# A change to a kernel

A Trainium2 kernel in Tile. Each change is traced through the code before it is run; then its result is given, and at the end why.

## The inputs

From the reference program:

~~~python
kernel_name = 'mk_macaron_d1_jaxref_r8_ac37a9'
_drawn_inputs = setup_inputs
def setup_inputs(seed: int=0):
    np.random.seed(seed)
    _w = jnp.asarray
    def _L0_attn_setup():
        import jax, jax.numpy as jnp
        import numpy as np
        D_MODEL = 128
        NUM_HEADS = 16
        D_K = D_MODEL // NUM_HEADS
        BATCH, SEQ = (2, 256)
        key = jax.random.key(seed)
        k = jax.random.split(key, 5)
        std = np.sqrt(2.0 / (D_MODEL + D_MODEL)).astype(np.float32)
        return {'x': jax.random.normal(k[0], (BATCH, SEQ, D_MODEL), dtype=jnp.float32), 'WQ': jax.random.normal(k[1], (D_MODEL, D_MODEL), dtype=jnp.float32) * std, 'WK': jax.random.normal(k[2], (D_MODEL, D_MODEL), dtype=jnp.float32) * std, 'WV': jax.random.normal(k[3], (D_MODEL, D_MODEL), dtype=jnp.float32) * std, 'WO': jax.random.normal(k[4], (D_MODEL, D_MODEL), dtype=jnp.float32) * std}
    _L0_attn_in = _L0_attn_setup()
    def _L0_ffn_setup():
        import jax, jax.numpy as jnp
        import numpy as np
        B, T, D, H, E, TOPK = (2, 256, 128, 256, 8, 2)
        key = jax.random.key(seed)
        ks = jax.random.split(key, 5)
        s_in = 1.0 / np.sqrt(D)
        s_hid = 1.0 / np.sqrt(H)
        return {'x': jax.random.normal(ks[0], (B, T, D), dtype=jnp.float32), 'gate_w': jax.random.normal(ks[1], (E, D), dtype=jnp.float32) * s_in, 'w1': jax.random.normal(ks[2], (E, H, D), dtype=jnp.float32) * s_in, 'w2': jax.random.normal(ks[3], (E, D, H), dtype=jnp.float32) * s_hid, 'w3': jax.random.normal(ks[4], (E, H, D), dtype=jnp.float32) * s_in}
    _L0_ffn_in = _L0_ffn_setup()
    _d = {'L0_attn_x': _L0_attn_in['x'], 'L0_attn_WQ': _L0_attn_in['WQ'], 'L0_attn_WK': _L0_attn_in['WK'], 'L0_attn_WV': _L0_attn_in['WV'], 'L0_attn_WO': _L0_attn_in['WO'], 'L0_ffn_gate_w': _L0_ffn_in['gate_w'], 'L0_ffn_w1': _L0_ffn_in['w1'], 'L0_ffn_w2': _L0_ffn_in['w2'], 'L0_ffn_w3': _L0_ffn_in['w3']}
    _x0 = _d['L0_attn_x']
    _d['L0_attn_x'] = jax.random.normal(jax.random.fold_in(jax.random.key(seed), 1), (16, 256, 128), dtype=_x0.dtype)
    del _x0
    return _d
def setup_inputs(seed=0):
    import zlib
    import numpy as np
    out = dict(_drawn_inputs(seed))
    spreads = {}
    factors = {}
    for name, (base, spread) in spreads.items():
        noise = np.random.default_rng([zlib.crc32(name.encode()), seed]).standard_normal(out[name].shape)
        drawn = base * np.exp(spread * noise) if base else spread * noise
        out[name] = jnp.asarray(drawn.astype(out[name].dtype))
    for name, factor in factors.items():
        out[name] = (out[name] * factor).astype(out[name].dtype)
    return out
~~~

## The kernel

This version passes the check below. Parts that the changes do not touch are left out, as marked.

~~~python
import itertools
from contextlib import ExitStack
from types import SimpleNamespace
import concourse.bass as bass
import concourse.tile as tile
from concourse import mybir
from concourse.bass import ts
from concourse.masks import make_identity
from concourse._compat import with_exitstack
FP = mybir.dt.float32
BF = mybir.dt.bfloat16
I32 = mybir.dt.int32
AF = mybir.ActivationFunctionType
ALU = mybir.AluOpType
AX = mybir.AxisListType
PSUM = bass.MemoryType.PSUM
P = 128
NB, SEQ, D = 16, 256, 128
NH, DK = 16, 8
NE, NHID = 8, 256
NHC = NHID // P
NG = NH // 4
SET = (0, 0, 0, 1)
FROM = ((0,) * 4, (DK,) * 4, (2 * DK,) * 4, (0, 0, DK, DK))
TOP = (24, 25, 26, 27)
BLK = 512
NBLK = NB * SEQ // BLK
TPB = BLK // P
NT = NB * SEQ // P
EPS = 1e-5
HT = NT // 2
JG = 3
NJG = 13
class InTurn:
    def __init__(self, *pools):
        self.pools = itertools.cycle(pools)
    def tile(self, *args, **kwargs):
        return next(self.pools).tile(*args, **kwargs)
class Part:
    def __init__(self, first, blocks, scratch):
        self.first, self.blocks = first, blocks
        self.ht = blocks * TPB
        self.nj = 2 * self.ht + NE - 1
        self.ng = -(-self.nj // JG)
        self.x, self.y = scratch
MASKED = -1e30
@with_exitstack
def macaron_kernel(
    ctx: ExitStack,
    tc: tile.TileContext,
    x: bass.AP,
    wq: bass.AP,
    wk: bass.AP,
    wv: bass.AP,
    wo: bass.AP,
    gate_w: bass.AP,
    w1: bass.AP,
    w3: bass.AP,
    w2: bass.AP,
    out: bass.AP,
):
    nc = tc.nc
    const = ctx.enter_context(tc.tile_pool(name="const", bufs=1))
    xpool = ctx.enter_context(tc.tile_pool(name="xpool", bufs=1))
    tpool = ctx.enter_context(tc.tile_pool(name="tpool", bufs=2))
    work = ctx.enter_context(tc.tile_pool(name="work", bufs=2))
    small = ctx.enter_context(tc.tile_pool(name="small", bufs=6))
    beginning = ExitStack()
    beginning.enter_context(
        tc.manual_schedule(
            engines={
                mybir.EngineType.PE,
                mybir.EngineType.Pool,
                mybir.EngineType.DVE,
                mybir.EngineType.Activation,
            }
        )
    )
    xs = []
    for t in range(NBLK):
        xs.append(xpool.tile([P, TPB, D], FP, tag=f"x{t}", name=f"x{t}"))
    def load_x(*blocks):
        for t in blocks:
            nc.sync.dma_start(
                out=xs[t], in_=x[ts(t, BLK), :].rearrange("(c p) d -> p c d", p=P)
            )
    def scratch(name, blocks):
        rows = Part(0, blocks, (None, None)).nj * P
        return tuple(tc.dram_tile([rows, D], FP, name=f"{name}_{s}") for s in "xy")
    places = [scratch(f"rows{i}", n) for i, n in enumerate((1, 3, 4))]
    ZW = 16
    zeros = const.tile([P, ZW * D], FP)
    nc.vector.memset(zeros, 0.0)
    def clear(i, queue=nc.sync):
        rows = places[i][0].rearrange("(p c) d -> p (c d)", p=P)
        n = rows.shape[1]
        for at in range(0, n, ZW * D):
            w = min(ZW * D, n - at)
            queue.dma_start(out=rows[:, at : at + w], in_=zeros[:, 0:w])
    gw_sb = const.tile([D, NE], FP)
    nc.scalar.dma_start(out=gw_sb, in_=gate_w)
    load_x(0, 1)
    clear(0)
    load_x(2, 3)
    w13_sb = const.tile([D, NE, 2, NHID], FP)
    w2_sb = const.tile([P, NHC, NE, D], FP)
    w13_f = w13_sb.rearrange("d e w h -> d (e w h)")
    w2_f = w2_sb.rearrange("p c e d -> p (c e d)")
    for n, w in enumerate((w1, w3)):
        nc.sync.dma_start(out=w13_sb[:, :, n, :], in_=w.rearrange("d (e h) -> d e h", h=NHID))
    nc.sync.dma_start(out=w2_sb, in_=w2)
    clear(1)
    load_x(4, 5, 6, 7)
    wq_in = const.tile([D, NG, 4, 32], FP)
    wk_in = const.tile([D, NG, 4, 32], FP)
    wv_sb = const.tile([D, D], FP)
    wo_sb = const.tile([D, D], FP)
    nc.sync.dma_start(out=wq_in.rearrange("d g i c -> d (g i c)"), in_=wq)
    nc.sync.dma_start(out=wk_in.rearrange("d g i c -> d (g i c)"), in_=wk)
    nc.sync.dma_start(out=wv_sb, in_=wv)
    nc.sync.dma_start(out=wo_sb, in_=wo)
    ident = const.tile([P, P], FP)
    make_identity(nc, ident)
    neg_half = const.tile([P, TPB], FP)
    nc.gpsimd.memset(neg_half, -0.5)
    rank = const.tile([P, HT, NE], FP)
    for e in range(NE):
        nc.gpsimd.memset(rank[:, :, e], float(NE - e))
    ones_b = const.tile([P, P], BF)
    nc.vector.memset(ones_b, 1.0)
    before_f = const.tile([P, P], FP)
    nc.gpsimd.memset(before_f, 1.0)
    nc.gpsimd.affine_select(
        out=before_f,
        in_=before_f,
        compare_op=ALU.is_gt,
        fill=0.0,
        base=0,
# ... lines 139 to 141 left out
    before_b = const.tile([P, P], BF)
    nc.vector.tensor_scalar(before_b, before_f, -1.0, None, ALU.add)
    zero8 = const.tile([P, NE], FP)
    nc.vector.memset(zero8, 0.0)
    goes_on = {}
    for blocks in (1, 3, 4):
        n = blocks * TPB
        go = const.tile([P, NE, n], FP, tag=f"goes_on{n}", name=f"goes_on{n}")
        nc.gpsimd.memset(go.rearrange("p e t -> p (e t)"), 1.0)
        nc.gpsimd.memset(go[:, :, 0], 0.0)
        goes_on[n] = go.rearrange("p e t -> p (e t)")
    jgrid_i = const.tile([1, NJG * 4, NE], I32)
    nc.gpsimd.iota(
        jgrid_i, pattern=[[JG, NJG], [1, 4], [0, NE]], base=0, channel_multiplier=0
    )
    jgrid = const.tile([1, NJG * 4, NE], FP)
    nc.vector.tensor_copy(jgrid, jgrid_i)
    logits = const.tile([P, NT, NE], FP)
    placed, mpads, tops, vaugs = [], [], [], []
    def cleared(shape, tag):
        t = const.tile(shape, FP, tag=tag, name=tag)
        names = " ".join("abcd"[: len(shape) - 1])
        nc.scalar.copy(t.rearrange(f"p {names} -> p ({names})"), zeros[:, 0:1024])
        return t
    def value_columns(i):
        vaugs.append(cleared([P, 2, NH, 32], f"vaug{i}"))
    def value_ones(i):
        va = vaugs[i]
        va6 = va.rearrange("p k (j m i) c -> p (k j) m i c", j=2, m=2)
        for m in range(2):
            nc.gpsimd.memset(va6[:, :, m, :, 16 * m + DK], 1.0)
    for i in range(2):
        mpads.append(cleared([P, 2, NG, 4, 32], f"mpad{i}")[:, :, 0 : NG // 2])
        tops.append(const.tile([P, NG, 4, 3], FP, tag=f"top{i}", name=f"top{i}"))
    for i in range(2):
        value_columns(i)
    def moments(t):
        return finished(moments_in_steps(t))
    def finished(steps):
        while True:
            try:
                next(steps)
            except StopIteration as e:
                return e.value
    def moments_in_steps(t):
        xt = xs[t]
        st = small.tile([P, TPB, 6], FP, tag="bnst", name="st")
        mv = small.tile([P, TPB, 2], FP, tag="bnmv", name="mv")
# ... lines 190 to 194 left out
        ve = small.tile([P, TPB], FP, tag="ve", name="ve")
        nc.vector.tensor_scalar(ve, mv[:, :, 1], EPS, None, ALU.add)
        rstd = small.tile([P, TPB], FP, tag="rstd", name="rstd")
        nc.gpsimd.tensor_tensor(rstd, ve, neg_half, ALU.pow)
        return mv, rstd
    def normed_in_steps(t, mv, rstd):
        less = small.tile([P, TPB], FP, tag="less", name="less")
        nc.vector.scalar_tensor_tensor(less, mv[:, :, 0], -1.0, rstd, ALU.mult, ALU.mult)
        yield
        xn = xpool.tile([P, TPB, D], FP, tag=f"xn{t}", name=f"xn{t}")
# ... lines 205 to 215 left out
    def normed_by_scalar(t, mv, rstd, shared=False):
        less = small.tile([P, TPB], FP, tag="less", name="less")
        nc.vector.scalar_tensor_tensor(less, mv[:, :, 0], -1.0, rstd, ALU.mult, ALU.mult)
        xn = xpool.tile([P, TPB, D], FP, tag=f"xn{t}", name=f"xn{t}")
        for c in range(TPB):
            if shared and c >= TPB // 2:
                nc.vector.tensor_scalar(
# ... lines 223 to 226 left out
                    ALU.subtract,
                    ALU.mult,
                )
                continue
# ... lines 231 to 238 left out
    def norm_in_steps(t):
        mv, rstd = yield from moments_in_steps(t)
        yield
        return (yield from normed_in_steps(t, mv, rstd))
    def transposed(t, xn, ps, cuts=1):
        pt = ps.tile([P, BLK], FP, tag="misc", name="pt")
        for c in range(TPB):
            nc.tensor.transpose(pt[:, ts(c, P)], xn[:, c, :], ident)
        xnT = tpool.tile([D, BLK], FP, tag=f"xnT{t % 2}", name=f"xnT{t}")
        for h in range(cuts):
            w = BLK // cuts
            nc.scalar.copy(xnT[:, ts(h, w)], pt[:, ts(h, w)])
        return xnT
    untaken = {}
    def gate_logits(t, xnT, ps, late=False):
        pl = ps.tile([P, TPB, NE], FP, tag="misc", name="pl")
        for c in range(TPB):
            nc.tensor.matmul(
                out=pl[:, c, :], lhsT=xnT[:, ts(c, P)], rhs=gw_sb, start=True, stop=True
            )
        untaken[t] = pl
        if not late:
            take_logits(t)
    def take_logits(t):
        nc.vector.tensor_copy(logits[:, ts(t, TPB), :], untaken.pop(t))
    def route(part, ps):
        return finished(route_in_steps(part, ps))
    def route_in_steps(part, ps, fine=False, placed_at=None):
        ht = part.ht
        full = [P, ht, NE]
        lg = logits[:, part.first * TPB : part.first * TPB + ht, :]
        def new(name, shape=full, dt=FP, bufs=2):
            if ht in shape:
                at = shape.index(ht)
                big = work.tile(
                    shape[:at] + [HT] + shape[at + 1 :], dt, tag=f"g_{name}", name=name, bufs=bufs
                )
                return big[tuple([slice(None)] * at + [slice(0, ht)])]
            return work.tile(shape, dt, tag=f"g_{name}", name=name, bufs=bufs)
        def over(v):
            return v.unsqueeze(2).to_broadcast(full)
        def first_max(v, n):
            m = new(f"m{n}", [P, ht])
            nc.vector.tensor_reduce(m, v, AX.X, ALU.max)
            r = new(f"r{n}")
            nc.vector.tensor_tensor(r, v, over(m), ALU.is_equal)
            if fine:
                yield
            nc.vector.tensor_tensor(r, r, rank[:, 0:ht, :], ALU.mult)
            rm = new(f"rm{n}", [P, ht])
            nc.vector.tensor_reduce(rm, r, AX.X, ALU.max)
            hot = new(f"hot{n}")
# ... lines 291 to 293 left out
        yield
        rest = new("rest")
        nc.vector.scalar_tensor_tensor(rest, hot1, -3.0e38, lg, ALU.mult, ALU.add)
        m2, hot2 = yield from first_max(rest, 2)
        yield
        bf = work.tile([P, NE * HT], BF, tag="g_both", name="both")[:, 0 : NE * ht]
        both = bf.rearrange("p (e t) -> p t e", e=NE)
        nc.vector.tensor_tensor(both, hot1, hot2, ALU.add)
        d = new("d", [P, ht])
        nc.vector.tensor_tensor(d, m2, m1, ALU.subtract)
        yield
        pp = (ps or pools["side"]).tile([P, 2, NE * ht], FP, tag="misc", name="pc")
        for n, w in enumerate((ones_b, before_b)):
            nc.tensor.matmul(out=pp[:, n, :], lhsT=w, rhs=bf, start=True, stop=True)
        sums = work.tile([P, NE * HT], FP, tag="g_sums", name="sums")[:, 0 : NE * ht]
        nc.vector.tensor_tensor_scan(sums, goes_on[ht], pp[:, 0, :], 0.0, ALU.mult, ALU.add)
        ahead = work.tile([P, NE * HT], FP, tag="g_ahead", name="ahead")[:, 0 : NE * ht]
        nc.vector.tensor_tensor(ahead, sums, pp[:, 1, :], ALU.add)
        yield
        count = sums[:, ht - 1 :: ht]
        ci = new("ci", [P, NE], I32)
        nc.vector.tensor_scalar(ci, count, float(P - 1), None, ALU.add)
        nc.vector.tensor_scalar(ci, ci, 7, None, ALU.arith_shift_right)
        nt = new("nt", [P, NE])
        nc.vector.tensor_copy(nt, ci)
        upto = new("upto", [P, NE])
        nc.vector.tensor_tensor_scan(upto, nt, zero8, 0.0, ALU.add, ALU.add)
        base = new("base", [P, NE])
        nc.vector.tensor_tensor(base, upto, nt, ALU.subtract)
        yield
        ex = new("ex", [P, ht])
        nc.scalar.activation(ex, d, AF.Exp)
        row = new("row")
        nc.vector.scalar_tensor_tensor(
            row,
            base.unsqueeze(1).to_broadcast(full),
            float(P),
            ahead.rearrange("p (e t) -> p t e", e=NE),
            ALU.mult,
            ALU.add,
        )
        rows = new("rows", [P, 2, ht])
        pick = new("pick")
        for n, hot in enumerate((hot1, hot2)):
            if fine and n:
                yield
            nc.vector.tensor_tensor(pick, hot, row, ALU.mult)
            nc.vector.tensor_reduce(rows[:, n, :], pick, AX.X, ALU.add)
        rowi = new("rowi", [P, 2, ht], I32, bufs=3)
        nc.vector.tensor_copy(rowi, rows)
        if placed_at is not None:
            placed_at(rowi)
        yield
        grid = [1, part.ng * 4, NE]
        past = work.tile([1, NJG * 4, NE], FP, tag="g_past", name="past")[:, 0 : part.ng * 4, :]
        nc.vector.tensor_tensor(
            past,
            jgrid[:, 0 : part.ng * 4, :],
            upto[0:1, :].unsqueeze(1).to_broadcast(grid),
            ALU.is_ge,
        )
        if fine:
            yield
        ej = work.tile([1, NJG * 4], FP, tag="g_ej", name="ej")[:, 0 : part.ng * 4]
        nc.vector.tensor_reduce(ej, past, AX.X, ALU.add)
        eji = work.tile([1, NJG * 4], I32, tag="g_eji", name="eji", bufs=3)
        nc.vector.tensor_scalar(eji[:, 0 : part.ng * 4], ej, float(NE - 1), None, ALU.min)
        den = new("den", [P, ht])
        nc.vector.tensor_scalar(den, ex, 2.0, 2.0, ALU.mult, ALU.add)
        c = new("c", [P, 2, ht], bufs=3)
        nc.vector.reciprocal(c[:, 0, :], den)
        nc.vector.tensor_tensor(c[:, 1, :], ex, c[:, 0, :], ALU.mult)
        return rowi, eji, c
    def scatter(part, xns, rowi):
        key = f"scatter{groups[0]}"
        groups[0] += 1
        for t in range(part.ht):
            for n in range(2):
                i = nc.gpsimd.indirect_dma_start(
                    out=part.x,
                    out_offset=bass.IndirectOffsetOnAxis(ap=rowi[:, n, t : t + 1], axis=0),
                    in_=xns[part.first + t // TPB][:, t % TPB, :],
                    in_offset=None,
                )
                apart(i, key)
                yield
    groups = [0]
    def apart(i, key):
        tc.declare_no_dep(i.ins, group=key, reason="rows of their own")
        tc.add_to_no_dep_group(key, i.ins)
    def experts(part, eji):
        loaded, xTs, gs, es, ws = {}, {}, {}, {}, {}
        ys = {}
        def tiles(g):
            return min(JG, part.nj - g * JG)
        def load(g):
            xg = work.tile([P, JG, D], FP, tag="xg", name="xg", bufs=3)
            n = tiles(g)
            nc.sync.dma_start(
                out=xg[:, 0:n, :],
                in_=part.x[g * JG * P : (g * JG + n) * P, :].rearrange("(c p) d -> p c d", p=P),
            )
            loaded[g] = xg
        def turn(g):
            _, es[g] = nc.values_load_multi_w_load_instructions(
                eji[0:1, 4 * g : 4 * g + tiles(g)],
                engines=[mybir.EngineType.PE, mybir.EngineType.DVE],
                min_val=0,
                max_val=NE - 1,
                skip_runtime_bounds_check_because="the values are held within the experts",
            )
            px = made.banks.x.tile([P, JG, P], FP, tag="x", name="px")
            xg = loaded.pop(g)
            for c in range(tiles(g)):
                nc.tensor.transpose(px[:, c, :], xg[:, c, :], ident)
            xT = work.tile([D, JG, P], FP, tag="xgT", name="xgT", bufs=2)
            nc.scalar.copy(xT[:, 0 : tiles(g), :], px[:, 0 : tiles(g), :])
            xTs[g] = xT
        def weigh(j):
            g, c = divmod(j, JG)
            wt = work.tile([D, 2 * NHC, P], FP, tag="wt", name="wt", bufs=3)
            nc.vector.tensor_copy(
                wt.rearrange("d k h -> d (k h)"),
                w13_f[:, bass.ds(es[g][c] * (2 * NHID), 2 * NHID)],
            )
            ws[j] = wt
        def hidden(j):
            g, c = divmod(j, JG)
            ph = made.banks.h.tile([P, 2, NHC, P], FP, tag="h", name="ph")
            wt = ws.pop(j)
            for k in range(2 * NHC):
                nc.tensor.matmul(
                    out=ph[:, k // NHC, k % NHC, :],
                    lhsT=wt[:, k, :],
                    rhs=xTs[g][:, c, :],
                    start=True,
                    stop=True,
                )
            gt = work.tile([P, NHC, P], FP, tag="gt", name="gt", bufs=4)
            if made.by_tanh:
                nc.scalar.activation(gt, ph[:, 0], AF.Tanh, scale=0.5)
            else:
                nc.scalar.activation(gt, ph[:, 0], AF.Silu)
            gs[j] = gt
            return ph
        def gated(j, ph):
            gt = gs[j]
            if made.by_tanh:
                nc.vector.scalar_tensor_tensor(gt, gt, 1.0, ph[:, 0], ALU.add, ALU.mult)
                nc.vector.scalar_tensor_tensor(gt, gt, 0.5, ph[:, 1], ALU.mult, ALU.mult)
            else:
                nc.vector.tensor_tensor(gt, gt, ph[:, 1], ALU.mult)
        def project(j):
            g, c = divmod(j, JG)
            if c == 0:
                ys[g] = made.banks.y.tile([P, JG, D], FP, tag="y", name="py")
            gt = gs.pop(j)
            for hc in range(NHC):
                nc.tensor.matmul(
                    out=ys[g][:, c, :],
                    lhsT=gt[:, hc, :],
                    rhs=w2_f[:, bass.ds(es[g][c] * D + hc * (NE * D), D)],
                    start=(hc == 0),
                    stop=(hc == NHC - 1),
                )
            if c == tiles(g) - 1:
                n = c + 1
                yg = work.tile([P, JG, D], FP, tag="yg", name="yg", bufs=3)
                nc.scalar.copy(yg[:, 0:n, :], ys.pop(g)[:, 0:n, :])
                nc.scalar.dma_start(
                    out=part.y[g * JG * P : (g * JG + n) * P, :].rearrange(
                        "(c p) d -> p c d", p=P
                    ),
                    in_=yg[:, 0:n, :],
                )
        def fetch():
            load(0)
            load(1)
        def begin(banks):
            made.banks = banks
            turn(0)
            weigh(0)
            weigh(1)
            made.begun = True
        def run():
            for j in range(part.nj + 2):
                made.at = j
                ph = hidden(j) if j < part.nj else None
                if j < part.nj and j % JG == 0:
                    g = j // JG
                    if g + 2 < part.ng:
                        load(g + 2)
                    if g + 1 < part.ng:
                        turn(g + 1)
                if j + 2 < part.nj:
                    weigh(j + 2)
                if ph is not None:
                    gated(j, ph)
                if 0 <= j - 2:
                    project(j - 2)
                yield
        made = SimpleNamespace(part=part, fetch=fetch, begin=begin, tiles=run(), begun=False, by_tanh=False)
        return made
    def combine(part, rowi, c, after_block):
        late = []
        def add():
            t, n, yt = late.pop(0)
            b, k = divmod(t, TPB)
            xt = xs[part.first + b]
            nc.vector.scalar_tensor_tensor(
                xt[:, k, :], yt, c[:, n, t : t + 1], xt[:, k, :], ALU.mult, ALU.add
            )
            if k == TPB - 1 and n == 1:
                after_block(part.first + b)
        for t in range(part.ht):
            for n in range(2):
                yt = work.tile([P, D], FP, tag="yt", name="yt", bufs=8)
                nc.gpsimd.indirect_dma_start(
                    out=yt,
                    out_offset=None,
                    in_=part.y,
                    in_offset=bass.IndirectOffsetOnAxis(ap=rowi[:, n, t : t + 1], axis=0),
                )
                late.append((t, n, yt))
                if len(late) > 4:
                    add()
                yield
        while late:
            add()
    tick = const.tile([P, 1], FP)
    def every_other(transfers):
        for _ in transfers:
            yield
            yield
    def psum(stack, name, bufs, side=None):
        return stack.enter_context(tc.tile_pool(name=name, bufs=bufs, space=PSUM, side=side))
    def expert_banks(stack, one, hidden, side=None):
        return SimpleNamespace(
            x=psum(stack, "ps_x", one, side),
            h=psum(stack, "ps_h", hidden, side),
            y=psum(stack, "ps_y", one, side),
        )
    def manual():
        return tc.manual_schedule(
            engines={
                mybir.EngineType.PE,
                mybir.EngineType.Pool,
                mybir.EngineType.DVE,
                mybir.EngineType.Activation,
            }
        )
    pools = {}
    def experts_of(
# ... lines 547 to 553 left out
        opened=None,
        ahead=True,
    ):
        following = None
        def transfer():
            nc.gpsimd.memset(tick, 0.0)
            return next(beside, done)
        done = object()
        with opened or ExitStack() as stack:
            one = 1 if side[1] else 2
            if opened is None:
                banks = expert_banks(stack, one, 3 if side[1] else 4)
            else:
                banks = work.banks
                more = psum(stack, "ps_h2", 2)
                banks.h = InTurn(banks.h, more)
            if side[0]:
                pools["first"], pools["banks"] = psum(stack, "ps_f", 1), side[0]
            if side[1]:
                pools["side"] = psum(stack, "ps_m", side[1])
            stack.enter_context(manual())
            if not work.begun:
                work.fetch()
                work.begin(banks)
            work.banks = banks
            for _ in work.tiles:
                j = work.at
                for _ in range(pulls(j)):
                    next(aside, None)
                for _ in range(rate(j) if j >= 2 else 0):
                    transfer()
                if j == work.part.nj:
                    for _ in aside:
                        pass
                    while ahead and transfer() is not done:
                        pass
                    if then is not None:
                        following = then()
                        following.fetch()
                        following.begin(banks)
            while transfer() is not done:
                pass
        return following
    def attention(after):
        NP = NH // 2
        normed, ahead, xns, routes = {}, {}, {}, []
        qps, kps, qms = {}, {}, {}
        moves = []
        routing = [False]
        def ready(t):
            ahead[t] = yield from norm_in_steps(t)
            yield
        def project(b):
            if b % 2 == 0:
                normed[b // 2] = transposed(b // 2, ahead[b // 2], pools["side"])
                yield
            xT = normed[b // 2][:, ts(b % 2, SEQ)]
            qp = qps[b] = work.tile([P, NG, SEQ], FP, tag="qp", name="qp", bufs=3)
            kp = kps[b] = work.tile([P, 2, SEQ], FP, tag="kp", name="kp", bufs=3)
            def columns(i, pp):
                nc.tensor.matmul(out=pp, lhsT=placed[i], rhs=xT, start=True, stop=True)
            def both():
                pp = pools["side"].tile([P, SEQ], FP, tag="misc", name="ppb")
                columns(2, pp)
                nc.scalar.activation(qp[:, NG - 1, :], pp, AF.Copy, scale=q_own[:, NG - 1 : NG])
                for to, of in ((0, P // 2), (P // 2, 0)):
                    to, of = slice(to, to + P // 2), slice(of, of + P // 2)
                    nc.scalar.activation(
                        kp[to, 1, :], pp[of, :], AF.Identity, bias=k_bias[to, 1:2]
                    )
            pp = pools["side"].tile([P, SEQ], FP, tag="misc", name="ppq")
            columns(0, pp)
            for j in range(NG - 1):
                nc.scalar.activation(qp[:, j, :], pp, AF.Copy, scale=q_own[:, j : j + 1])
            yield
            pp = pools["side"].tile([P, SEQ], FP, tag="misc", name="ppk")
            columns(1, pp)
            nc.scalar.activation(kp[:, 0, :], pp, AF.Identity, bias=k_bias[:, 0:1])
            yield
            both()
            yield
            va = vaugs[b % 3]
            pv = pools["side"].tile([P, 2, D], FP, tag="misc", name="pv")
            for kt in range(2):
                nc.tensor.matmul(
                    out=pv[:, kt, :], lhsT=xT[:, ts(kt, P)], rhs=wv_sb, start=True, stop=True
                )
            va6 = va.rearrange("p k (j m i) c -> p (k j) m i c", j=2, m=2)
            pv6 = pv.rearrange("p k (j m i c) -> p (k j) m i c", j=2, m=2, i=4)
            for m in range(2):
                nc.scalar.copy(va6[:, :, m, :, 16 * m : 16 * m + DK], pv6[:, :, m, :, :])
            yield
        def first_scores(b, p, s):
            j, i0 = p // 2, 2 * (p % 2)
            qp, kp = qps[b], kps[b]
            for to, q, k in ((slice(0, 256), 1, slice(0, 256)), (slice(256, 384), 0, slice(0, 128))):
                for u in range(2):
                    r = slice(32 * (i0 + u), 32 * (i0 + u) + 32)
                    nc.tensor.matmul(
                        out=s[u][:, to],
                        lhsT=qp[r, j, ts(q, P)],
                        rhs=kp[r, SET[j], k],
                        start=(q == 1),
                        stop=False,
                    )
                yield
        def second_scores(b, p, s):
            j, i0 = p // 2, 2 * (p % 2)
            qm, kp = qms[b], kps[b]
            for to, k, q in ((slice(0, 128), 1, slice(128, 256)), (slice(128, 384), 0, slice(0, 256))):
                for u in range(2):
                    r = slice(32 * (i0 + u), 32 * (i0 + u) + 32)
                    nc.tensor.matmul(
                        out=s[:, u, to],
                        lhsT=kp[r, SET[j], ts(k, P)],
                        rhs=qm[r, j, q],
                        start=True,
                        stop=True,
                    )
                yield
        def maxima(b, p, s):
            j, i0 = p // 2, 2 * (p % 2)
            for u in range(2):
                nc.tensor.matmul(
                    out=s[u][:, 128:384], lhsT=ident_b, rhs=mask_qk, start=False, stop=True
                )
            for u in range(2):
# ... lines 681 to 686 left out
        def weights(s):
            pT = work.tile([P, 2, 384], FP, tag="pT", name="pT", bufs=5)
# ... lines 689 to 700 left out
        def scores(b, p):
            s2 = pools["second"].tile([P, 2, 512], FP, tag="w", name="sw") if b >= 0 else None
            s1 = None
            if b + 1 < NB:
                s1 = [pools["first"].tile([P, 512], FP, tag="m", name="sm", bufs=pools["banks"]) for _ in range(2)]
# ... lines 706 to 713 left out
        def gather_tops(b, jj):
            m, top = mpads[b % 2], tops[b % 2]
            def cols(q):
                return m[:, q, jj, :, TOP[2 * jj] : TOP[2 * jj] + 2].rearrange("p i j -> p j i")
            g = slice(2 * jj, 2 * jj + 2)
            nc.vector.tensor_tensor(cols(1), top[:, g, :, 0], top[:, g, :, 1], ALU.max)
            nc.vector.tensor_copy(cols(0), top[:, g, :, 2])
        def fold(b, jj):
            m = mpads[b % 2]
            if jj == 0:
                qms[b] = work.tile([P, NG, SEQ], FP, tag="qm", name="qm")
            pm = pools["side"].tile([P, SEQ], FP, tag="misc", name="pm")
            for q in range(2):
                nc.tensor.transpose(
                    pm[:, ts(q, P)], m[:, q, jj, :, :].rearrange("p i c -> p (i c)"), ident
                )
            for j in range(2 * jj, 2 * jj + 2):
                nc.vector.scalar_tensor_tensor(
# ... lines 732 to 734 left out
                    qps[b][:, j, :],
                    ALU.mult,
                    ALU.add,
                )
        def values(b, j, pTs, o):
            va = vaugs[b % 3]
            for kt, at, q in ((0, slice(128, 384), slice(0, 256)), (1, slice(0, 128), slice(128, 256))):
                for i in range(4):
                    nc.tensor.matmul(
                        out=o[32 * i : 32 * i + 32, j // 2, q],
                        lhsT=va[:, kt, 4 * j + i, :],
                        rhs=pTs[i // 2][:, i % 2, at],
                        start=(j % 2 == 0 and kt == 0),
                        stop=(j % 2 == 1 and kt == 1),
                    )
        def finish(b, o):
            oT = work.tile([P, 2, SEQ], FP, tag="oT", name="oT")
            nc.scalar.copy(oT, o)
            yield
            pq = pools["side"].tile([P, 2, 2, P], FP, tag="misc", name="pq")
            for q in range(2):
                for jj in range(2):
                    nc.tensor.transpose(pq[:, q, jj, :], oT[:, jj, ts(q, P)], ident)
            heads = pq.rearrange("p q j (i m c) -> p (q j) i m c", i=4, m=2)
            rc = small.tile([P, 4, 4, 2], FP, tag="rc", name="rc")
            nc.vector.reciprocal(rc, heads[:, :, :, :, DK])
            on = work.tile([P, 2, D], FP, tag="on", name="on")
            on6 = on.rearrange("p q (j m i c) -> p (q j) m i c", j=2, m=2, i=4)
            for m in range(2):
                nc.vector.tensor_tensor(
                    on6[:, :, m, :, :],
                    heads[:, :, :, m, 0:DK],
                    rc[:, :, :, m].unsqueeze(3).to_broadcast([P, 4, 4, DK]),
                    ALU.mult,
                )
            yield
            pt = pools["side"].tile([D, SEQ], FP, tag="misc", name="pt_o")
            for q in range(2):
                nc.tensor.transpose(pt[:, ts(q, P)], on[:, q, :], ident)
            onT = work.tile([D, SEQ], FP, tag="onT", name="onT")
            nc.scalar.copy(onT, pt)
            yield
            po = pools["side"].tile([P, 2, D], FP, tag="misc", name="po")
            for q in range(2):
                nc.tensor.matmul(
                    out=po[:, q, :], lhsT=onT[:, ts(q, P)], rhs=wo_sb, start=True, stop=True
                )
            xb = xs[b // 2][:, ts(b % 2, 2), :]
            nc.vector.tensor_tensor(xb, xb, po, ALU.add)
            if b % 2:
# ... lines 785 to 793 left out
                part = after[h]
                if t == part.first + part.blocks - 1:
                    routing[0] = True
                    yield
                    def move(rowi):
                        moves[0] = itertools.chain(moves[0], scatter(part, xns, rowi))
                    routes.append(
                        (yield from route_in_steps(part, None, True, move))
                    )
                    routing[0] = False
        coming_blocks = [None]
        def opening():
# ... lines 806 to 818 left out
        def steps(transfers, last_batch):
            moves.append(every_other(transfers))
            PROJECT = ((3, 5, 7), (1, 3))
            VALUES = ((4, 7), (4, 7))
            BLOCK = ((), (2, 3, 5, 6, 7))
            ENDED = ((2, 3, 4, 6, 7), (3, 6, 7))
            OLDER = ((), (1, 2, 3, 4, 5))
            ended, older, last = iter(()), iter(()), None
            coming = iter(())
            for b in range(NB):
# ... lines 829 to 835 left out
                for p in range(NP):
# ... lines 837 to 840 left out
                    if p == 0:
                        gather_tops(b, 1)
                        if last is not None:
                            values(b - 1, NG - 1, *last)
                            older = itertools.chain(older, ended)
                            ended = finish(b - 1, last[1])
# ... lines 847 to 857 left out
                    if p in ENDED[odd]:
                        next(ended, None)
                    if p in OLDER[odd] or routing[0] or b == NB - 1:
                        next(older, None)
                    if p in BLOCK[odd]:
# ... lines 863 to 865 left out
                    if p and p % 2 == 0:
                        if o is None:
                            o = pools["out"].tile([P, 2, SEQ], FP, tag="o", name="o")
                        values(b, p // 2 - 1, pTs[p - 2 : p], o)
                last = (pTs[NP - 2 :], o)
            values(NB - 1, NG - 1, *last)
            ending = finish(NB - 1, last[1])
            next(ending)
            return itertools.chain(older, ended, ending)
        return opening, steps, routes, moves
    ahead = [Part(0, 1, places[0]), Part(1, 3, places[1]), Part(4, 4, places[2])]
    after = [Part(0, 4, places[2]), Part(4, 3, places[1]), Part(7, 1, places[0])]
    stats, xns, xnTs, routes = {}, {}, {}, []
    def normed(t):
        xns[t] = normed_by_scalar(t, *stats[t])
    with tc.tile_pool(name="ps_first", bufs=8, space=PSUM) as ps:
        def turned(t, cuts=1):
            xnTs[t] = transposed(t, xns[t], ps, cuts)
        def gate(t):
            gate_logits(t, xnTs[t], ps, late=True)
        def some(steps, n):
            for _ in range(n):
                next(steps)
        stats[0] = moments(0)
        m1 = moments_in_steps(1)
        next(m1)
        xns[0] = normed_by_scalar(0, *stats[0], shared=True)
        stats[1] = finished(m1)
        turned(0, 2)
# ... lines 895 to 917 left out
        for _ in scatter(ahead[0], xns, routes[0][0]):
# ... lines 919 to 931 left out
    ident_b = const.tile([P, P], BF)
    mask_f = const.tile([P, P], FP)
    mask_two = const.tile([P, 2, P], BF)
    mask_qk = mask_two.rearrange("p i c -> p (i c)")
    own4 = const.tile([P, 4], FP)
    k_bias = const.tile([P, 2], FP)
    q_own = const.tile([P, NG], FP)
    top_own = const.tile([P, NG], FP)
    def constants():
        nc.vector.tensor_copy(ident_b, ident)
        nc.gpsimd.memset(mask_f, 0.0)
        nc.gpsimd.affine_select(
# ... lines 944 to 954 left out
        yield
        rows4 = ident.rearrange("p (i c) -> p i c", c=32)
        for j in range(NG):
            nc.vector.tensor_reduce(top_own[:, j : j + 1], ident[:, TOP[j] :: 32], AX.X, ALU.add)
        nc.vector.tensor_reduce(k_bias[:, 0:1], top_own[:, 0:3], AX.X, ALU.add, negate=True)
        nc.vector.tensor_reduce(k_bias[:, 1:2], top_own[:, 3:4], AX.X, ALU.add, negate=True)
        yield
        for j in range(NG):
# ... lines 963 to 969 left out
        w_sb = const.tile([D, 3, 4, 32], FP, tag="w_placed", name="w_placed")
        nc.gpsimd.memset(w_sb, 0.0)
        for n, w_in in enumerate((wq_in, wk_in)):
            for j in range(NG - 1):
                at = FROM[j][0]
                nc.gpsimd.tensor_copy(w_sb[:, n, :, at : at + DK], w_in[:, j, :, 0:DK])
            for h in range(2):
                at, to = FROM[NG - 1][2 * h], 2 * (h ^ n)
                nc.gpsimd.tensor_copy(
                    w_sb[:, 2, to : to + 2, at : at + DK],
                    w_in[:, NG - 1, 2 * h : 2 * h + 2, 0:DK],
                )
# ... lines 982 to 984 left out
    def others():
        part = ahead[2]
        blocks = range(part.first, part.first + part.blocks)
        for s in range(part.blocks + 2):
            t = part.first + s
            if t in blocks:
                normed(t)
            if t + 2 in blocks:
                stats[t + 2] = moments(t + 2)
            if t - 1 in blocks:
# ... lines 995 to 1001 left out
    def following(moves):
        while True:
            if next(moves[0], 0) is None:
                yield
            elif len(left_routes) == len(after):
                return
            else:
                yield
    def back(part, route, after_block):
        return combine(part, route[0], route[2], after_block)
    def store(t):
        nc.sync.dma_start(
            out=out[ts(t, BLK), :].rearrange("(c p) d -> p c d", p=P), in_=xs[t]
        )
    none = lambda t: None
    opening, steps, left_routes, left_moves = attention(after)
    tiles = experts(ahead[0], routes[0][1])
    tiles = experts_of(
        tiles,
        second,
        others(),
        (0, 2),
        rate=lambda j: 2,
        then=lambda: experts(ahead[1], routes[1][1]),
    )
    tiles = experts_of(
        tiles,
        scatter(ahead[2], xns, routes[2][0]),
        constants(),
        rate=lambda j: 2,
        then=lambda: experts(ahead[2], routes[2][1]),
# ... lines 1033 to 1048 left out
    def last_batch():
        if not behind:
            right.close()
            pools["side"] = one
            behind.append(experts(after[0], left_routes[0][1]))
            behind[0].by_tanh = True
            behind[0].fetch()
            return None
        behind[0].begin(expert_banks(opened, 1, 2, "right"))
        return lambda: next(behind[0].tiles)
# ... lines 1059 to 1062 left out
    tiles = experts_of(
        behind[0],
        following(left_moves),
        ending,
        (0, 2),
        rate=lambda j: 2,
# ... lines 1069 to 1071 left out
    tiles = experts_of(
        tiles,
        back(after[0], left_routes[0], store),
        then=lambda: experts(after[2], left_routes[2][1]),
        ahead=False,
    )
# ... lines 1078 to 1083 left out
    for _ in back(after[2], left_routes[2], store):
        pass
def kernel(**inputs):
# ... lines 1087 to 1089 left out
    def given(name):
        return np.asarray(inputs[f"L0_{name}"])
    def heads(w):
        padded = np.zeros((D, NH, 32), w.dtype)
        padded[:, :, :DK] = w.reshape(D, NH, DK)
        return padded.reshape(D, NH * 32)
# ... lines 1096 to 1108 left out
    for name, a in laid.items():
        a = np.ascontiguousarray(a)
        arrays[f"in_{name}"] = a
        args.append(
            nc.dram_tensor(f"in_{name}", a.shape, mybir.dt.from_np(a.dtype), kind="ExternalInput").ap()
        )
    args.append(nc.dram_tensor("out_y", (NB * SEQ, D), FP, kind="ExternalOutput").ap())
# ... lines 1116 to 1120 left out
~~~

## The check

Each version is built for the chip and then run in the instruction-level simulator with its race detector on. The run must end, and the outputs must be finite and agree with the reference within bounds. A version can fail by a data race, a semaphore race, a deadlock, NaN or inf, wrong values, a read of memory that it has not written, or a refusal by the build. The simulator fills memory that was never written with NaN and refuses most reads of bytes that still belong to an earlier tile. Tile gives a tile its slot at its first write; tiles of one tag take their slots in the order in which the code first writes them, while other ready work may be reordered; a deadlock over slots is found when the kernel is built.

## Change 1, to the kernel above

~~~diff
--- before.py
+++ after.py
@@ -31,6 +31,7 @@
 HT = NT // 2
 JG = 3
 NJG = 13
+SPARE = 3
 class InTurn:
     def __init__(self, *pools):
         self.pools = itertools.cycle(pools)
@@ -40,8 +41,10 @@
     def __init__(self, first, blocks, scratch):
         self.first, self.blocks = first, blocks
         self.ht = blocks * TPB
-        self.nj = 2 * self.ht + NE - 1
+        self.most = 2 * self.ht + NE - 1
+        self.nj = self.most - SPARE
         self.ng = -(-self.nj // JG)
+        self.grid = -(-self.most // JG)
         self.x, self.y = scratch
 MASKED = -1e30
 @with_exitstack
@@ -85,7 +88,7 @@
                 out=xs[t], in_=x[ts(t, BLK), :].rearrange("(c p) d -> p c d", p=P)
             )
     def scratch(name, blocks):
-        rows = Part(0, blocks, (None, None)).nj * P
+        rows = Part(0, blocks, (None, None)).most * P
         return tuple(tc.dram_tile([rows, D], FP, name=f"{name}_{s}") for s in "xy")
     places = [scratch(f"rows{i}", n) for i, n in enumerate((1, 3, 4))]
     ZW = 16
@@ -111,6 +114,11 @@
     nc.sync.dma_start(out=w2_sb, in_=w2)
     clear(1)
     load_x(4, 5, 6, 7)
+    for _, y in places:
+        nc.sync.dma_start(
+            out=y[y.shape[0] - SPARE * P :, :].rearrange("(p c) d -> p (c d)", p=P),
+            in_=zeros[:, 0 : SPARE * D],
+        )
     wq_in = const.tile([D, NG, 4, 32], FP)
     wk_in = const.tile([D, NG, 4, 32], FP)
     wv_sb = const.tile([D, D], FP)
@@ -344,20 +352,22 @@
         if placed_at is not None:
             placed_at(rowi)
         yield
-        grid = [1, part.ng * 4, NE]
-        past = work.tile([1, NJG * 4, NE], FP, tag="g_past", name="past")[:, 0 : part.ng * 4, :]
+        n = part.grid * 4
+        grid = [1, n, NE]
+        past = work.tile([1, NJG * 4, NE], FP, tag="g_past", name="past")[:, 0:n, :]
         nc.vector.tensor_tensor(
             past,
-            jgrid[:, 0 : part.ng * 4, :],
+            jgrid[:, 0:n, :],
             upto[0:1, :].unsqueeze(1).to_broadcast(grid),
             ALU.is_ge,
         )
         if fine:
             yield
-        ej = work.tile([1, NJG * 4], FP, tag="g_ej", name="ej")[:, 0 : part.ng * 4]
+        ej = work.tile([1, NJG * 4], FP, tag="g_ej", name="ej")[:, 0:n]
         nc.vector.tensor_reduce(ej, past, AX.X, ALU.add)
-        eji = work.tile([1, NJG * 4], I32, tag="g_eji", name="eji", bufs=3)
-        nc.vector.tensor_scalar(eji[:, 0 : part.ng * 4], ej, float(NE - 1), None, ALU.min)
+        eji = work.tile([1, NJG * 4 + 1], I32, tag="g_eji", name="eji", bufs=3)
+        nc.vector.tensor_scalar(eji[:, 0:n], ej, float(NE - 1), None, ALU.min)
+        nc.vector.tensor_copy(eji[:, NJG * 4 : NJG * 4 + 1], upto[0:1, NE - 1 : NE])
         den = new("den", [P, ht])
         nc.vector.tensor_scalar(den, ex, 2.0, 2.0, ALU.mult, ALU.add)
         c = new("c", [P, 2, ht], bufs=3)
@@ -466,6 +476,66 @@
                     ),
                     in_=yg[:, 0:n, :],
                 )
+        def rest():
+            counted = nc.values_load(
+                eji[0:1, NJG * 4 : NJG * 4 + 1],
+                min_val=0,
+                max_val=part.most,
+                skip_runtime_bounds_check_because="tiles are counted by the routing",
+            )
+            banks = made.banks
+            few = range(part.nj, part.most)
+            rows = slice(part.nj * P, part.most * P)
+            with tc.If(counted > part.nj):
+                xg = work.tile([P, JG, D], FP, tag="xg", name="xg", bufs=3)
+                nc.sync.dma_start(
+                    out=xg, in_=part.x[rows, :].rearrange("(c p) d -> p c d", p=P)
+                )
+                px = banks.x.tile([P, JG, P], FP, tag="x", name="px")
+                for c in range(SPARE):
+                    nc.tensor.transpose(px[:, c, :], xg[:, c, :], ident)
+                xT = work.tile([D, JG, P], FP, tag="xgT", name="xgT", bufs=2)
+                nc.scalar.copy(xT, px)
+                wt = work.tile([D, SPARE, 2 * NHC, P], FP, tag="w_rest", name="w_rest", bufs=1)
+                py = banks.y.tile([P, JG, D], FP, tag="y", name="py")
+                for c, j in enumerate(few):
+                    at = 4 * (j // JG) + j % JG
+                    _, (e,) = nc.values_load_multi_w_load_instructions(
+                        eji[0:1, at : at + 1],
+                        engines=[mybir.EngineType.PE, mybir.EngineType.DVE],
+                        min_val=0,
+                        max_val=NE - 1,
+                        skip_runtime_bounds_check_because="the values are held within the experts",
+                    )
+                    nc.vector.tensor_copy(
+                        wt[:, c].rearrange("d k h -> d (k h)"),
+                        w13_f[:, bass.ds(e * (2 * NHID), 2 * NHID)],
+                    )
+                    ph = banks.h.tile([P, 2, NHC, P], FP, tag="h", name="ph")
+                    for k in range(2 * NHC):
+                        nc.tensor.matmul(
+                            out=ph[:, k // NHC, k % NHC, :],
+                            lhsT=wt[:, c, k, :],
+                            rhs=xT[:, c, :],
+                            start=True,
+                            stop=True,
+                        )
+                    gt = work.tile([P, NHC, P], FP, tag="gt", name="gt", bufs=4)
+                    nc.scalar.activation(gt, ph[:, 0], AF.Silu)
+                    nc.vector.tensor_tensor(gt, gt, ph[:, 1], ALU.mult)
+                    for hc in range(NHC):
+                        nc.tensor.matmul(
+                            out=py[:, c, :],
+                            lhsT=gt[:, hc, :],
+                            rhs=w2_f[:, bass.ds(e * D + hc * (NE * D), D)],
+                            start=(hc == 0),
+                            stop=(hc == NHC - 1),
+                        )
+                yg = work.tile([P, JG, D], FP, tag="yg", name="yg", bufs=3)
+                nc.scalar.copy(yg, py)
+                nc.scalar.dma_start(
+                    out=part.y[rows, :].rearrange("(c p) d -> p c d", p=P), in_=yg
+                )
         def fetch():
             load(0)
             load(1)
@@ -492,7 +562,9 @@
                 if 0 <= j - 2:
                     project(j - 2)
                 yield
-        made = SimpleNamespace(part=part, fetch=fetch, begin=begin, tiles=run(), begun=False, by_tanh=False)
+        made = SimpleNamespace(
+            part=part, fetch=fetch, begin=begin, tiles=run(), rest=rest, begun=False, by_tanh=False
+        )
         return made
     def combine(part, rowi, c, after_block):
         late = []
@@ -591,6 +663,7 @@
                         following = then()
                         following.fetch()
                         following.begin(banks)
+            work.rest()
             while transfer() is not done:
                 pass
         return following
~~~

### Trace

1. The hunks, in order.
 - `SPARE = 3` is new.
 - `Part`: `most` is the old `nj`; `nj` falls by 3; `grid` is the old `ng`.
 - `scratch` sizes DRAM rows by `most`.
 - A loop writes zeros to the last 384 rows of each `y` on the sync queue.
 - `route_in_steps` uses `part.grid * 4`; `eji` grows from 52 to 53 columns, and column 52 takes `upto[0:1, 7:8]`.
 - `rest()` is new: a register load, a `tc.If`, tiles of tags `xg`, `xgT`, `gt`, `yg`, `x`, `h`, `y`, and a new SBUF tag `w_rest`.
 - `made` carries `rest`; `experts_of` calls `work.rest()` after the tile loop.

2. Counts. For 1, 3 and 4 blocks, `ht` is 4, 12, 16; `most` is 15, 31, 39; `nj` is 12, 28, 36; `ng` is 4, 10, 12; `grid` is 5, 11, 13. The DRAM rows remain 15, 31 and 39 times 128, so scattered rows still fit. With 28 tiles the last group has `tiles(9) = 1`, and `project` closes at `c == 0`, storing one tile. The branch covers tiles 28 to 30, adjoining that store without overlap.

3. Does `eji` hold the branch's experts? `at = 4 * (j // JG) + j % JG`. For `nj = 12`: 16, 17, 18, with 20 columns written. For 28: 37, 38, 40, with 44 written. For 36: 48, 49, 50, with 52 written. Column 52 gets its own `tensor_copy`, a VectorE write to SBUF from float to int32; the counts are small integers and exact. `jgrid` holds `3g + c` in each group of four, so these columns name the right tile.

4. Is `counted` the number of used tiles? `upto` is the running sum of `nt`, and `nt` is `(count + 127) >> 7`. Its last entry is the total. `count` comes from the ones matmul, so partition 0 has the global count. Tile `nj` is used exactly when the total exceeds `nj`. The condition `counted > part.nj` matches, and the maximum is `2*ht + 7 = most`.

5. Could a gather meet `y` rows never written when the branch is skipped? `combine` passes the whole `part.y` as source. The zero loop covers `y[y.shape[0] - 384 :]`, viewed as [128, 384], from `zeros[:, 0:384]`, which the memset wrote. The lower `nj` tiles are written by `project`. Together they cover all rows. In a second use of a scratch, skipped rows hold old finite data that no `rowi` names. That closes the `y` side.

6. The branch reads `part.x[rows, :]`. `clear(0)` and `clear(1)` fill all `most` rows, since `rows.shape[1]` follows the tensor's size. The call for scratch 2 is not among the printed lines; the diff does not alter it or its row count.

7. Slots at `rest()`. Before it, `following.begin` has loaded groups 0 and 1 of the next part and turned group 0.
 - `xg`, 3 slots: next group 0 is already transposed, next group 1 is waiting, and the branch takes a third. The following load has group 0's slot available.
 - `wt` is not used by the branch, so the next part's two prepared weights are untouched.
 - `gt`, 4 slots: all older tiles have been consumed by `project`. `yg` has 3 and waits only on stores already issued.
 - `x`: the next part's `px` has been copied out. `y`: the last group's bank is emptied by the copy in `project`. `h`: `gated` has read every older tile.

8. `xgT` has 2 slots and needs more care. Next group 0 lives in one; the branch's `xT` takes the slot of the finished part. Then `run()` at `j = 0` calls `turn(1)` before `hidden(1)` and `hidden(2)` read next group 0. Would `turn(1)` be handed the live slot? Under strict rotation it would wait for later PE reads. The allocator draws on a pool of free slots, and the branch's tile is dead by then while group 0's is not, so the dead slot is available. No cycle follows from the printed code.

9. PSUM and operand rules inside the branch. `px` and `py` are 1536 bytes per partition, `ph` is 2048: one bank each. Every hidden matmul is start and stop in its own columns. The projection runs `hc = 0, 1` to completion for each `c` before the next `c`, so no second open group clears another's bits; the Trainium skill's PSUM page warns that a first matmul clears written bits over its bank and quadrants, leaving the data. `scalar.copy(yg, py)` reads all three finished slices. `tensor_tensor(gt, gt, ph[:, 1])` has one PSUM input. Both DMAs are SBUF and DRAM.

10. Does `Silu` change the result where `by_tanh` is set? The other form computes `(tanh(x/2) + 1) * x * 0.5`, which is x times sigmoid: the same function.

11. SBUF space grows by `w_rest`: 3*4*128*4 = 6144 bytes. The sum, with 32-byte padding and three `vaug` tiles:
 - const 69248
 - xpool 32768
 - tpool 8192
 - small 2112
 - work, attention tags: 12288 + 6144 + 8192 + 15360 + 4096 + 2048 + 2048 = 50176
 - work, expert tags: 4608 + 3072 + 6144 + 4096 + 4608 + 4096 = 26624
 - work, routing tags: 16352

 This gives 205472 before and 211616 after. `eji` stays at 224 bytes padded. The Trainium skill's SBUF page gives about 208 KiB usable. The visible margin is about 1,200 bytes. Tiles in the left-out lines could narrow it; the printed ones fit.

12. Registers and control. `es` values of the next part were loaded before the branch and are not reassigned by it. `counted` serves every engine that meets the `If`. The branch is one unit for the scheduler, inside a manual schedule; dependencies of `eji`, `part.x` and `part.y` are tracked on tiles. Later `combine` gathers are emitted after `rest()`, so the conditional store precedes them in program order. `eji` has 3 slots for six routings; `rest()` of the first part precedes the fourth routing.

13. Shorter loops. `experts_of` drains `aside` and, when `ahead`, `beside` at `j == work.part.nj`, which still occurs because `run()` goes to `nj + 1`. The early pulls in the last batch depend partly on left-out lines; `at` is tracked by the generator itself.

14. Weighing. No step found a wrong index, an unwritten read or an unordered access. The riskiest new access is the branch's `xT` in `xgT` between two live groups, closed by its last read inside the branch and the free-slot allocation. What remains is the tight SBUF total and the builder's handling of a conditional inside a manual schedule, which would show as a build refusal. The forecast is a pass.

Verdict before the run: it passes the check (chance of passing: 66 in 100).

### Result

The version passed the check.

## Why change 1 passed

A near version deadlocked:

~~~text
DeadlockException: Deadlock detected!
Tile xg_1055 (needed by I-1050, BassTileConditionalBlock from kernel.py::482) is waiting for a slot of tag 'xg' (without tag= or offset=, a tile's tag is its name) of pool 'work' (bufs=3); only 1 of that tag's slots is held (by xg_1016), but this control-flow block can't start until as many are free as its body uses.
If the tiles on a line above must be live at the same time, raise bufs= for their tag or give some of them another tag.
  line 1178, in kernel: with tile.TileContext(nc) as tc:
~~~

From that version to this one (the hunks that bear on the fault; 4 others are left out):

~~~diff
--- before.py
+++ after.py
@@ -480,6 +485,19 @@
             )
             banks = made.banks
+            few = range(part.nj, part.most)
+            rows = slice(part.nj * P, part.most * P)
             with tc.If(counted > part.nj):
-                for j in range(part.nj, part.most):
+                xg = work.tile([P, JG, D], FP, tag="xg", name="xg", bufs=3)
+                nc.sync.dma_start(
+                    out=xg, in_=part.x[rows, :].rearrange("(c p) d -> p c d", p=P)
+                )
+                px = banks.x.tile([P, JG, P], FP, tag="x", name="px")
+                for c in range(SPARE):
+                    nc.tensor.transpose(px[:, c, :], xg[:, c, :], ident)
+                xT = work.tile([D, JG, P], FP, tag="xgT", name="xgT", bufs=2)
+                nc.scalar.copy(xT, px)
+                wt = work.tile([D, SPARE, 2 * NHC, P], FP, tag="w_rest", name="w_rest", bufs=1)
+                py = banks.y.tile([P, JG, D], FP, tag="y", name="py")
+                for c, j in enumerate(few):
                     at = 4 * (j // JG) + j % JG
                     _, (e,) = nc.values_load_multi_w_load_instructions(
@@ -490,14 +508,6 @@
                         skip_runtime_bounds_check_because="the values are held within the experts",
                     )
-                    rows = slice(j * P, (j + 1) * P)
-                    xg = work.tile([P, JG, D], FP, tag="xg", name="xg", bufs=3)
-                    nc.sync.dma_start(out=xg[:, 0, :], in_=part.x[rows, :])
-                    px = banks.x.tile([P, JG, P], FP, tag="x", name="px")
-                    nc.tensor.transpose(px[:, 0, :], xg[:, 0, :], ident)
-                    xT = work.tile([D, JG, P], FP, tag="xgT", name="xgT", bufs=2)
-                    nc.scalar.copy(xT[:, 0, :], px[:, 0, :])
-                    wt = work.tile([D, 2 * NHC, P], FP, tag="wt", name="wt", bufs=3)
                     nc.vector.tensor_copy(
-                        wt.rearrange("d k h -> d (k h)"),
+                        wt[:, c].rearrange("d k h -> d (k h)"),
                         w13_f[:, bass.ds(e * (2 * NHID), 2 * NHID)],
                     )
~~~

The easiest place to break was slots inside `with tc.If(counted > part.nj):`. The rule comes from the message: a control-flow block "can't start until as many are free as its body uses". At `work.rest()`, `following.fetch()` and `following.begin(banks)` have loaded the next part's groups 0 and 1 and turned only group 0, so one `xg` slot is held by group 1 until `turn(1)`, which is issued after the block.

The near version made an `xg` for each of three tiles in the body. That asks for all 3 slots while one stays held, likely group 1's `xg_1016`; the block waits on a release that comes after it.

This version makes one `xg` before the loop, with `[P, JG, D]` holding all three tiles, so one held and one needed fit in 3. The same counting holds elsewhere: one `xgT` beside the next group's one in 2; `w_rest` in place of three `wt`, of which `weigh(0)` and `weigh(1)` hold two; three `gt` of 4, older ones being consumed. The near body's three `xgT` against `bufs=2` and three `wt` would probably also have stuck; the message names only `xg`.

On a chip. No chip run of this version is shown, and a pass in the simulator leaves that open.

The trace in hindsight. The forecast was right. Step 7 decided it: it counted group 1's held `xg` plus one for the branch against 3, and saw that `wt` is untouched. It did not state that the block needs all its body's slots free before it starts; step 12 came nearest with "one unit for the scheduler". Step 7 credits `following.begin` with the loads of groups 0 and 1 that `following.fetch()` issues. Step 8 rested on an assumed free-slot allocation, and steps 6, 11, 12 and 13 partly on left-out lines. The result settles that the SBUF total fits, that no slot cycle remains and that the builder accepts the conditional in a manual schedule. Whether the branch was taken in this check is not shown.

To carry over. When a conditional block is added among rotating tiles, then for each tag with slots held past the block by work already issued, count every tile the block's whole body creates plus those held, and compare the sum with `bufs`.
